# A change to a kernel

A Trainium2 kernel in Tile for eight cores. Each change is traced through the code before it is run; then its result is given, and at the end why.

## The inputs

From the reference program:

~~~python
kernel_name = 'mk_flamingo_gated_d1_seqx_r4_38a899'
~~~

The reference program's inputs, by name, type and shape, before any split over the cores:

~~~text
x: bfloat16 [8, 256, 256]
ctx_512: bfloat16 [8, 256, 128]
g_xattn: bfloat16 [1]
g_ffn: bfloat16 [1]
L0_xattn_Wq: bfloat16 [256, 256]
L0_xattn_bq: bfloat16 [256]
L0_xattn_Wk: bfloat16 [128, 256]
L0_xattn_bk: bfloat16 [256]
L0_xattn_Wv: bfloat16 [128, 256]
L0_xattn_bv: bfloat16 [256]
L0_xattn_Wo: bfloat16 [256, 256]
L0_xattn_bo: bfloat16 [256]
L0_ffn_w1: bfloat16 [8, 256, 704]
L0_ffn_w3: bfloat16 [8, 256, 704]
L0_ffn_w2: bfloat16 [8, 704, 256]
~~~

## The kernel

This version passes the check below.

~~~python
from concourse import bass, mybir
from concourse.libnrt import ArmIdentity, get_dma_mask_from_physical
BF = mybir.dt.bfloat16
F32 = mybir.dt.float32
ALU = mybir.AluOpType
ACT = mybir.ActivationFunctionType
AX = mybir.AxisListType
GROUPS = [list(range(8))]
EIGHT = ("core_a", "core_b", "hbm")
PLACE = {a.logical: a.pa for a in (ArmIdentity(k, n=128) for k in range(128))}
LIMIT = 78.0
EPS_ROOTS = (0.050537109375, 0.00244140625)
def split_mask(mask, n):
    engines = [k for k in range(16) if mask >> k & 1]
    return [sum(1 << k for k in engines[i::n]) for i in range(n)]
def input_shard_spec():
    return {
        "x": (EIGHT, None, None),
        "ctx_512": (EIGHT, None, None),
        "L0_ffn_w1": (EIGHT, None, None),
        "L0_ffn_w3": (EIGHT, None, None),
        "L0_ffn_w2": (EIGHT, None, None),
    }
def kernel(tc, ins, outs):
    nc = tc.nc
    with (
        tc.sbuf_pool(name="const", bufs=1) as cp,
        tc.sbuf_pool(name="work", bufs=2) as wp,
        tc.sbuf_pool(name="pt", bufs=8) as ptp,
        tc.psum_pool(name="ps_s", bufs=2) as pss,
        tc.psum_pool(name="ps_m", bufs=4) as psm,
    ):
        with tc.manual_schedule():
            body(tc, nc, ins, outs[0], cp, wp, ptp, pss, psm)
def body(tc, nc, ins, out, cp, wp, ptp, pss, psm):
    xcr = cp.tile([128, 2, 256], BF, name="xcr")
    rsr = cp.tile([128, 2], F32, name="rsr")
    x2r = cp.tile([128, 2, 256], BF, name="x2r")
    every = cp.tile([128, 2, 8, 256], BF, name="every")
    safe_all = cp.tile([16, 8, 4], BF, name="safe_all")
    xcr_x = cp.tile([128, 2, 256], BF, name="xcr_x")
    rsr_x = cp.tile([128, 2], F32, name="rsr_x")
    x2r_x = cp.tile([128, 2, 256], BF, name="x2r_x")
    every_x = cp.tile([128, 2, 8, 256], BF, name="every_x")
    brow = cp.tile([128, 2, 16, 32], BF, name="brow")
    nc.vector.memset(brow[:], 0.0)
    ones = cp.tile([128, 256], BF, name="ones")
    nc.vector.memset(ones[:], 1.0)
    zeros = cp.tile([128, 272], BF, name="zeros")
    nc.vector.memset(zeros[:], 0.0)
    wk_pad = cp.tile([128, 16, 32], BF, name="wk_pad")
    nc.vector.memset(wk_pad[:, :, 16:32], 0.0)
    wq_pad = cp.tile([128, 2, 16, 32], BF, name="wq_pad")
    nc.vector.memset(wq_pad[:, :, :, 16:32], 0.0)
    member = cp.tile([128, 4], BF, name="member")
    nc.vector.memset(member[:], 0.0)
    for j in range(4):
        nc.vector.memset(member[32 * j:32 * j + 32, j:j + 1], 1.0)
    bv_row = cp.tile([128, 256], BF, name="bv_row")
    nc.vector.memset(bv_row[:], 0.0)
    wo = cp.tile([128, 3, 256], BF, name="wo")
    nc.vector.memset(wo[:, 2, :], 0.0)
    wo_c = cp.tile([128, 3, 258], BF, name="wo_c")
    nc.vector.memset(wo_c[:, :, 256:258], 0.0)
    wo_sum = cp.tile([128, 3], F32, name="wo_sum")
    wo_mean = cp.tile([128, 3], F32, name="wo_mean")
    xm = cp.tile([128, 2, 258], BF, name="xm")
    for k, root in enumerate(EPS_ROOTS):
        nc.gpsimd.memset(xm[:, :, 256 + k:257 + k], root)
    v_aug = cp.tile([128, 2, 16, 17], BF, name="v_aug")
    nc.vector.memset(v_aug[:, :, :, 16:17], 1.0)
    x_sb = cp.tile([128, 2, 256], BF, name="x_sb")
    x_in = ins["x"][0, :, :].rearrange("(p t) d -> t p d", t=2)
    nc.sync.dma_start(out=x_sb[:, 0, :], in_=x_in[0])
    ctx_sb = cp.tile([128, 2, 128], BF, name="ctx_sb")
    nc.scalar.dma_start(out=ctx_sb[:], in_=ins["ctx_512"][0, :, :].rearrange("(p k) c -> p k c", k=2))
    wk_sb = cp.tile([128, 256], BF, name="wk_sb")
    nc.sync.dma_start(out=wk_sb[:], in_=ins["L0_xattn_Wk"][:, :])
    wq_sb = cp.tile([128, 2, 256], BF, name="wq_sb")
    nc.scalar.dma_start(out=wq_sb[:], in_=ins["L0_xattn_Wq"][:, :].rearrange("(k p) c -> p k c", p=128))
    nc.scalar.preload_act_table(ACT.Exp)
    nc.sync.dma_start(out=x_sb[:, 1, :], in_=x_in[1])
    g_sb = cp.tile([128, 2], BF, name="g_sb")
    nc.sync.dma_start(out=g_sb[:, 0:1], in_=ins["g_xattn"][:].unsqueeze(0).partition_broadcast(128))
    nc.sync.dma_start(out=g_sb[:, 1:2], in_=ins["g_ffn"][:].unsqueeze(0).partition_broadcast(128))
    wv_sb = cp.tile([128, 256], BF, name="wv_sb")
    nc.sync.dma_start(out=wv_sb[:], in_=ins["L0_xattn_Wv"][:, :])
    nc.sync.dma_start(out=bv_row[0:1, :], in_=ins["L0_xattn_bv"][:].unsqueeze(0))
    nc.sync.dma_start(out=wo[0:1, 2, :], in_=ins["L0_xattn_bo"][:].unsqueeze(0))
    for k in range(2):
        nc.sync.dma_start(out=wo[:, k, :], in_=ins["L0_xattn_Wo"][k * 128:k * 128 + 128, :])
    w1_sb = cp.tile([128, 2, 768], BF, name="w1_sb")
    w3_sb = cp.tile([128, 2, 768], BF, name="w3_sb")
    w2_sb = cp.tile([128, 6, 256], BF, name="w2_sb")
    for k in range(2):
        nc.sync.dma_start(out=w1_sb[:, k, 0:704], in_=ins["L0_ffn_w1"][0, k * 128:k * 128 + 128, :])
    for k in range(2):
        nc.sync.dma_start(out=w3_sb[:, k, 0:704], in_=ins["L0_ffn_w3"][0, k * 128:k * 128 + 128, :])
    for k, n in ((0, 2), (2, 2), (4, 1)):
        nc.sync.dma_start(
            out=w2_sb[:, k:k + n, :], in_=ins["L0_ffn_w2"][0, k * 128:(k + n) * 128, :].rearrange("(k p) f -> p k f", p=128),
        )
    nc.sync.dma_start(out=w2_sb[0:64, 5, :], in_=ins["L0_ffn_w2"][0, 640:704, :])
    mhalf = cp.tile([128, 1], F32, name="mhalf")
    nc.gpsimd.memset(mhalf[:], -0.5)
    for i, b in ((1, "L0_xattn_bk"), (0, "L0_xattn_bq")):
        nc.gpsimd.dma_start(out=brow[0:1, i, :, 0:16], in_=ins[b][:].unsqueeze(0).rearrange("o (h i) -> o h i", i=16))
    ident = cp.tile([128, 128], BF, name="ident")
    nc.gpsimd.affine_select(
        out=ident[:], in_=ones[:, 0:128], compare_op=ALU.is_equal, fill=0.0, base=0,
        pattern=[[-1, 128]], channel_multiplier=1,
    )
    tg = cp.tile([128, 2], F32, name="tg")
    warm = psm.tile([128, 256], F32, name="warm", tag="m")
    def warm_up(n):
        for _ in range(n):
            nc.tensor.matmul(warm[:], lhsT=ones[:, 0:128], rhs=ones[:], start=True, stop=True)
    def turn(src, dst, evac, wide=False):
        n = src.shape[1] // 128
        if wide:
            ps = pss.tile([128, 2048], BF, name="ps_t", tag="s")[:, 0:n * 128].rearrange("p (k c) -> p k c", k=n)
        else:
            ps = psm.tile([128, n, 128], BF, name="ps_t", tag="m")
        for k in range(n):
            nc.tensor.transpose(ps[:, k, :], src[:, k * 128:(k + 1) * 128], ident[:])
        evac(out=dst, in_=ps[:, :, :])
    def power(rs):
        nc.gpsimd.tensor_tensor(out=rs[:], in0=rs[:], in1=mhalf[:], op=ALU.pow)
    def rstd(var, name, eps, engine=nc.gpsimd):
        rs = wp.tile([128, 1], F32, name=name)
        engine.tensor_scalar(out=rs[:], in0=var, scalar1=eps, scalar2=None, op0=ALU.add)
        power(rs)
        return rs
    ctxT = cp.tile([128, 2, 128], BF, name="ctxT")
    kT = cp.tile([128, 4, 256], BF, name="kT")
    km = cp.tile([128, 4], F32, name="km")
    km4 = cp.tile([128, 4, 4], BF, name="km4")
    qTs = [cp.tile([128, 4, 128], BF, name=f"qT{t}") for t in range(2)]
    safes = [cp.tile([128, 1], F32, name=f"safe{g}") for g in range(4)]
    mvs = [cp.tile([128, 2], F32, name=f"mv{t}") for t in range(2)]
    xnTs = [cp.tile([128, 2, 128], BF, name=f"xnT{t}") for t in range(2)]
    wk_l = wk_pad[:].rearrange("p h i -> p (h i)")
    wq_l = wq_pad[:].rearrange("p k h i -> p k (h i)")
    b_l = brow[:].rearrange("p b h i -> p b (h i)")
    V, A = nc.vector.tensor_copy, nc.scalar.copy
    def stats(t):
        st = wp.tile([128, 6], F32, name="st")
        nc.vector.bn_stats(out=st[:], in_=x_sb[:, t, :])
        nc.vector.bn_aggr(out=mvs[t][:], in_=st[:])
    def normed(t, rs, engine=nc.vector):
        xn = wp.tile([128, 256], BF, name="xn")
        engine.tensor_scalar(out=xn[:], in0=x_sb[:, t, :], scalar1=mvs[t][:, 0:1], scalar2=rs[:], op0=ALU.subtract, op1=ALU.mult)
        return xn
    def bias(ps, b, c, n):
        nc.tensor.matmul(ps, lhsT=b_l[:, b, c * 128:(c + 1) * 128], rhs=ones[:, 0:n], start=True, stop=False)
    def idle(ps, n):
        for _ in range(n):
            nc.tensor.matmul(ps, lhsT=zeros[:, 0:128], rhs=ones[:, 0:ps.shape[1]], start=False, stop=False)
    def key(ps, c):
        nc.tensor.matmul(ps, lhsT=wk_l[:, c * 128:(c + 1) * 128], rhs=ctxT[:], start=False, stop=True)
    def query(ps, t, c):
        for k in range(2):
            nc.tensor.matmul(ps, lhsT=wq_l[:, k, c * 128:(c + 1) * 128], rhs=xnTs[t][:, k, :], start=False, stop=(k == 1))
    def bound_keys(c, n, src):
        nc.vector.tensor_reduce(out=km[:, c:c + n], in_=src, axis=AX.X, op=ALU.max, apply_absolute_value=True)
        nc.gpsimd.tensor_tensor(
            out=km4[:, c:c + n, :], in0=km[:, c:c + n].unsqueeze(2).to_broadcast([128, n, 4]),
            in1=member[:].unsqueeze(1).to_broadcast([128, n, 4]), op=ALU.mult,
        )
    def largest(qm, src):
        nc.vector.tensor_reduce(out=qm, in_=src, axis=AX.X, op=ALU.max, apply_absolute_value=True)
    def bound(c2, qm, b_ps):
        for cc in range(2):
            nc.tensor.matmul(
                b_ps[:, 4 * cc:4 * cc + 4], lhsT=qm[:, cc:cc + 1].to_broadcast([128, 128]), rhs=km4[:, 2 * c2 + cc, :],
                start=True, stop=True,
            )
    def judge(g, b_ps, limit):
        ok = wp.tile([128, 8], F32, name="ok")
        nc.vector.tensor_scalar(
            out=ok[:], in0=b_ps, scalar1=limit, scalar2=None, op0=ALU.is_le, op1=ALU.min, accum_out=safes[g][:],
        )
    def rest(ps, n):
        for _ in range(n):
            nc.tensor.matmul(ps, lhsT=zeros[:, 0:128], rhs=zeros[:, 0:ps.free_size()], start=True, stop=True)
    def queries(t, c2):
        ps = psm.tile([128, 264], F32, name="q_ps", tag="m")
        for cc in range(2):
            q = ps[:, cc * 128:cc * 128 + 128]
            bias(q, 0, c2 * 2 + cc, 128)
            query(q, t, c2 * 2 + cc)
        return ps
    def largest_queries(ps):
        qm = wp.tile([128, 2], BF, name="qm")
        largest(qm[:], ps[:, 0:256].rearrange("p (c q) -> p c q", c=2))
        return qm
    def judge_queries(t, c2, ps):
        judge(2 * t + c2, ps[:, 256:264], 4.0 * LIMIT)
    def keep_queries(t, c2, ps, scale=1.0, engine=nc.vector):
        engine.tensor_scalar(
            out=qTs[t][:, c2 * 2:c2 * 2 + 2, :], in0=ps[:, 0:256].rearrange("p (c q) -> p c q", c=2),
            scalar1=scale, scalar2=0.25, op0=ALU.mult, op1=ALU.mult,
        )
    def value_tile():
        return psm.tile([128, 2, 256], F32, name="ps_v", tag="m")
    def values(ps, k):
        nc.tensor.matmul(ps[:, k, :], lhsT=ctxT[:, k, :], rhs=wv_sb[:], start=True, stop=False)
        nc.tensor.matmul(ps[:, k, :], lhsT=ones[:, 0:128], rhs=bv_row[:], start=False, stop=True)
    def keep_values(ps, k):
        nc.vector.tensor_copy(out=v_aug[:, k, :, 0:16], in_=ps[:, k, :].rearrange("p (h i) -> p h i", i=16))
    pts = {}
    o_pss = {}
    ys = {}
    ycs = {}
    oTs = {}
    rls = {}
    def scores_in(n, shift=None, between=None):
        t, c2, jp = n // 4, n // 2 % 2, n % 2
        s_ps = pss.tile([128, 2, 2, 2, 128], F32, name="s_ps", tag="s")
        if shift is not None:
            for jj in range(2):
                j = jp * 2 + jj
                for cc in range(2):
                    nc.tensor.matmul(
                        s_ps[:, jj, cc, :, :], lhsT=minus[32 * j:32 * j + 16, :],
                        rhs=shift[32 * j:32 * j + 16, c2 * 2 + cc, :].unsqueeze(1).to_broadcast([16, 2, 128]),
                        start=(cc == 0), stop=False,
                    )
        for cc in range(2):
            if between is not None and cc == 1:
                between()
            for kc in range(2):
                for jj in range(2):
                    j, c = jp * 2 + jj, c2 * 2 + cc
                    nc.tensor.matmul(
                        s_ps[:, jj, cc, kc, :],
                        lhsT=kT[32 * j:32 * j + 16, c, kc * 128:(kc + 1) * 128],
                        rhs=qTs[t][32 * j:32 * j + 16, c, :],
                        start=(shift is None), stop=(shift is None or (cc == 1 and kc == 1)),
                    )
        return s_ps
    def scores_out(n, s_ps, shift=None):
        t, c2 = n // 4, n // 2 % 2
        pt = ptp.tile([128, 2, 2, 2, 128], BF, name="pt")
        if n < 4 and shift is None:
            nc.scalar.activation(out=pt[:], in_=s_ps[:], func=ACT.Exp, scale=safes[n // 2][:])
        else:
            nc.scalar.activation(out=pt[:], in_=s_ps[:], func=ACT.Exp)
        pts[n] = pt
    def scores(n, shift=None):
        scores_out(n, scores_in(n, shift), shift)
    def open_sum(t, c2):
        o_pss[t, c2] = psm.tile([128, 8, 17], F32, name="o_ps", tag="m")[:, :, :]
    def start_sum(t, c2, extra=0):
        if (t, c2) not in o_pss:
            open_sum(t, c2)
        for k in range(1 + extra):
            nc.tensor.matmul(o_pss[t, c2], lhsT=zeros[:, 0:128], rhs=zeros[:, 0:136], start=(k == 0), stop=False)
    def weighted(n, extra=0):
        t, c2, jp = n // 4, n // 2 % 2, n % 2
        o_ps = o_pss[t, c2]
        for _ in range(extra):
            nc.tensor.matmul(o_ps, lhsT=zeros[:, 0:128], rhs=zeros[:, 0:136], start=False, stop=False)
        for jj in range(2):
            for cc in range(2):
                h = cc * 4 + jp * 2 + jj
                for kc in range(2):
                    nc.tensor.matmul(
                        o_ps[:, h, :], lhsT=pts[n][:, jj, cc, kc, :], rhs=v_aug[:, kc, c2 * 8 + h, :],
                        start=False, stop=(jp == 1 and jj == 1 and cc == 1 and kc == 1),
                    )
    ons = {}
    def reciprocals(t, c2):
        if c2 == 0:
            oTs[t] = wp.tile([128, 2, 128], BF, name="oT")
            ons[t] = wp.tile([128, 16, 16], BF, name="on")
        rls[t, c2] = wp.tile([128, 8], F32, name="rl")
        nc.vector.reciprocal(out=rls[t, c2][:], in_=o_pss[t, c2][:, :, 16])
    def divide(t, c2):
        nc.vector.tensor_tensor(
            out=ons[t][:, c2 * 8:c2 * 8 + 8, :], in0=o_pss[t, c2][:, :, 0:16],
            in1=rls[t, c2][:].unsqueeze(2).to_broadcast([128, 8, 16]), op=ALU.mult,
        )
    def turn_o(t, c0, n, wide=False):
        turn(ons[t][:].rearrange("p h i -> p (h i)")[:, c0 * 128:(c0 + n) * 128], oTs[t][:, c0:c0 + n, :], V, wide)
    def turn_half(t, c2, back=None):
        if back is None:
            back = pss.tile([128, 2048], BF, name="back_ps", tag="s")[:, 0:128]
        nc.tensor.transpose(back, ons[t][:, c2 * 8:c2 * 8 + 8, :].rearrange("p h i -> p (h i)"), ident[:])
        nc.vector.tensor_copy(out=oTs[t][:, c2, :], in_=back)
    def sum_wo(k, n):
        nc.vector.tensor_reduce(out=wo_sum[:, k:k + n], in_=wo[:, k:k + n, :], axis=AX.X, op=ALU.add)
    def average_wo(k, n, engine):
        engine.tensor_scalar(
            out=wo_mean[:, k:k + n], in0=wo_sum[:, k:k + n], scalar1=1.0 / 256.0, scalar2=None, op0=ALU.mult,
        )
    def centre_wo(k, engine=nc.vector):
        engine.tensor_scalar(
            out=wo_c[:, k, 0:256], in0=wo[:, k, :], scalar1=wo_mean[:, k:k + 1], scalar2=tg[:, 0:1],
            op0=ALU.subtract, op1=ALU.mult,
        )
    def centred_bias(t):
        ycs[t] = psm.tile([128, 258], F32, name="yc_ps", tag="m")
        nc.tensor.matmul(ycs[t][:], lhsT=ident[:], rhs=xm[:, t, :], start=True, stop=False)
        nc.tensor.matmul(ycs[t][:], lhsT=ones[:, 0:128], rhs=wo_c[:, 2, :], start=False, stop=False)
    def centred(t, c2):
        nc.tensor.matmul(ycs[t][:], lhsT=oTs[t][:, c2, :], rhs=wo_c[:, c2, :], start=False, stop=(c2 == 1))
    def project_bias(t):
        ys[t] = psm.tile([128, 256], F32, name="y_ps", tag="m")
        nc.tensor.matmul(ys[t][:], lhsT=ones[:, 0:128], rhs=wo[:, 2, :], start=True, stop=False)
    def project(t, c2):
        nc.tensor.matmul(ys[t][:], lhsT=oTs[t][:, c2, :], rhs=wo[:, c2, :], start=False, stop=(c2 == 1))
    def send(src, to, sem):
        return cc_.remote_dma_broadcast_einops(to, src, remote_sem=sem, rearrange="R (S i) d -> S (R i) d")
    def send_xc(t, to, sem):
        xc = wp.tile([128, 256], BF, name="xc")
        nc.vector.tensor_copy(out=xc[:], in_=ycs[t][:, 0:256])
        return send(xc[:], to[:, t, :], sem), xc
    def add_x2(t):
        x2 = wp.tile([128, 256], BF, name="x2")
        nc.vector.scalar_tensor_tensor(
            out=x2[:], in0=ys[t][:], scalar=tg[:, 0:1], in1=x_sb[:, t, :], op0=ALU.mult, op1=ALU.add,
        )
        return x2
    def squares(t):
        sq = wp.tile([128, 258], BF, name="sq")
        rs = wp.tile([128, 1], F32, name="rsf")
        nc.scalar.activation(out=sq[:], in_=ycs[t][:], func=ACT.Square, scale=1.0 / 16.0, accum_out=rs[:])
        return rs
    def gate(rs):
        scal = wp.tile([128, 1], F32, name="scal")
        nc.vector.tensor_tensor(out=scal[:], in0=rs, in1=tg[:, 1:2], op=ALU.mult)
        return scal
    def ffn_up(ps, w, xT, lo, hi):
        for f in range(lo, hi):
            for k in range(2):
                nc.tensor.matmul(
                    ps(f), lhsT=w[:, k, f * 128:f * 128 + 128], rhs=xT[:, k, :], start=(k == 0), stop=(k == 1),
                )
    def wide_ps():
        p = pss.tile([128, 1024], F32, name="u_ps", tag="s")
        return lambda f, n=1: p[:, f * 128:(f + n) * 128]
    def part_ps(f0, n0):
        p = psm.tile([128, n0 * 128], F32, name="g_ps", tag="m")
        return lambda f, n=1: p[:, (f - f0) * 128:(f - f0 + n) * 128]
    def turn_ps():
        return psm.tile([128, 2, 128], BF, name="turn_ps", tag="m")
    def ffn_norm(xc, rs):
        xs = wp.tile([128, 256], BF, name="xs")
        nc.vector.tensor_scalar(out=xs[:], in0=xc, scalar1=rs, scalar2=None, op0=ALU.mult)
        return xs
    def ffn_turn(xs, evac, name):
        ps = turn_ps()
        xT = wp.tile([128, 2, 128], BF, name=name)
        for k in range(2):
            nc.tensor.transpose(ps[:, k, :], xs[:, k * 128:k * 128 + 128], ident[:])
        evac(out=xT[:], in_=ps[:])
        return xT
    def ffn_keep(u_sb, u, f, n, evac):
        evac(out=u_sb[:, f:f + n, :].rearrange("p f c -> p (f c)"), in_=u(f, n))
    def ffn_silu(g, f, n=2):
        sg = wp.tile([128, n * 128], BF, name=f"sg{n}", bufs=4 // n + 1)
        nc.scalar.activation(out=sg[:], in_=g(f, n), func=ACT.Silu)
        return sg
    def ffn_act(hT, sg, u, f, n=2):
        nc.vector.tensor_tensor(out=hT[:, f:f + n, :].rearrange("p f c -> p (f c)"), in0=sg[:], in1=u, op=ALU.mult)
    def ffn_down(f_ps, hT, lo, hi):
        for f in range(lo, hi):
            nc.tensor.matmul(f_ps, lhsT=hT[:, f, :], rhs=w2_sb[:, f, :], start=(f == 0), stop=(f == 5))
    def ffn_out(x2, f_ps, scal):
        res = wp.tile([128, 256], BF, name="res")
        nc.vector.scalar_tensor_tensor(out=res[:], in0=f_ps, scalar=scal[:], in1=x2, op0=ALU.mult, op1=ALU.add)
        return res
    out_t = out[:, :, :].rearrange("b (p t) d -> t p b d", t=2)
    def send_home(t, res, sems):
        for arm in tc.SwitchCoreId([mybir.EngineType.Pool, mybir.EngineType.SP], n=128):
            me = arm.logical % 8
            first = arm.logical - me
            home = PLACE[first]
            assert all(PLACE[first + r].die_id == home.die_id for r in range(4))
            sem = sems[0] if me < 4 else sems[-1]
            cc_.remote_dma_fused([
                bass.RemoteDMATransfer(
                    dma_engine_mask=mask,
                    srcs=[res[b * 16:(b + 1) * 16, :]],
                    dsts=[bass.Dst(every[me * 16:(me + 1) * 16, t, b, :], rid=arm.pa.rid, pnc=home.pnc, write_sem=sem.sem)],
                )
                for b, mask in enumerate(split_mask(get_dma_mask_from_physical(arm.pa.phys, home.phys), 8))
            ])
            if me == 0:
                n = len(sems)
                for i in range(n):
                    lo, hi = i * 8 // n, (i + 1) * 8 // n
                    cc_.wait_inc(sems[i], sum(
                        get_dma_mask_from_physical(PLACE[first + r].phys, home.phys).bit_count() for r in range(lo, hi)
                    ), acquire=[every[lo * 16:hi * 16, t, :, :]])
                    nc.sync.dma_start(out=out_t[t][lo * 16:hi * 16], in_=every[lo * 16:hi * 16, t, :, :])
    warm_up(8)
    stats(0)
    rs0 = rstd(mvs[0][:, 1:2], "rs", 1e-5, nc.vector)
    turn(ctx_sb[:].rearrange("p k c -> p (k c)"), ctxT[:], A)
    nc.vector.tensor_copy(out=wk_pad[:, :, 0:16], in_=wk_sb[:].rearrange("p (h i) -> p h i", i=16))
    k0 = [pss.tile([128, 1024], F32, name="k0_ps", tag="s") for c in range(2)]
    for c in range(2):
        bias(k0[c][:, 0:256], 1, c, 256)
    nc.gpsimd.tensor_copy(out=wq_pad[:, :, :, 0:16], in_=wq_sb[:].rearrange("p k (h i) -> p k h i", i=16))
    for c in range(2):
        key(k0[c][:, 0:256], c)
        nc.scalar.copy(out=kT[:, c, :], in_=k0[c][:, 0:256])
    xn0 = normed(0, rs0)
    stats(1)
    rs1 = rstd(mvs[1][:, 1:2], "rs", 1e-5)
    turn(xn0[:], xnTs[0][:], V)
    q00 = [psm.tile([128, 128], F32, name="q00_ps", tag="m") for c in range(2)]
    twin = psm.tile([128, 264], F32, name="twin_ps", tag="m")
    bias(twin[:, 0:128], 0, 0, 128)
    for c in range(2):
        bias(q00[c][:], 0, c, 128)
    query(twin[:, 0:128], 0, 0)
    bias(twin[:, 128:256], 0, 1, 128)
    query(twin[:, 128:256], 0, 1)
    for c in range(2):
        query(q00[c][:], 0, c)
    bound_keys(0, 2, kT[:, 0:2, :])
    qm00 = largest_queries(twin)
    nc.scalar.activation(out=tg[:], in_=g_sb[:], func=ACT.Tanh)
    for c in range(2):
        nc.scalar.mul(out=qTs[0][:, c, :], in_=q00[c][:], mul=0.25)
    with tc.collective(replica_groups=GROUPS, shared_outs=[xcr[:], rsr[:], x2r[:], every[:], safe_all[:]], sems=9) as cc_:
        k1 = psm.tile([128, 2, 256], F32, name="k1_ps", tag="m")
        for c in range(2):
            bias(k1[:, c, :], 1, c + 2, 256)
            key(k1[:, c, :], c + 2)
        nc.scalar.copy(out=kT[:, 2:4, :], in_=k1[:])
        bound(0, qm00, twin[:, 256:264])
        s0 = scores_in(0)
        xn1 = normed(1, rs1)
        judge(0, twin[:, 256:264], 4.0 * LIMIT)
        scores_out(0, s0)
        turn(xn1[:], xnTs[1][:], V)
        q01 = queries(0, 1)
        scores(1)
        bound_keys(2, 2, kT[:, 2:4, :])
        keep_queries(0, 1, q01)
        qm01 = largest_queries(q01)
        q10 = queries(1, 0)
        qm10 = largest_queries(q10)
        s2 = scores_in(2)
        bound(1, qm01, q01[:, 256:264])
        judge_queries(0, 1, q01)
        scores_out(2, s2)
        v_ps = value_tile()
        values(v_ps, 0)
        bound(0, qm10, q10[:, 256:264])
        judge_queries(1, 0, q10)
        keep_queries(1, 0, q10, safes[2][:])
        values(v_ps, 1)
        for k in range(2):
            keep_values(v_ps, k)
        for t in range(2):
            nc.gpsimd.tensor_scalar(out=xm[:, t, 0:256], in0=x_sb[:, t, :], scalar1=mvs[t][:, 0:1], scalar2=None, op0=ALU.subtract)
        nc.gpsimd.memset(w2_sb[64:128, 5, :], 0.0)
        for w in (w1_sb, w3_sb):
            nc.gpsimd.memset(w[:, :, 704:768], 0.0)
        scores(3)
        open_sum(0, 0)
        q11 = queries(1, 1)
        qm11 = largest_queries(q11)
        sum_wo(0, 2)
        average_wo(0, 2, nc.gpsimd)
        centre_wo(0, nc.gpsimd)
        rest(o_pss[0, 0], 4)
        scores(4)
        start_sum(0, 0, 2)
        weighted(0)
        bound(1, qm11, q11[:, 256:264])
        judge_queries(1, 1, q11)
        keep_queries(1, 1, q11, safes[3][:])
        sum_wo(2, 1)
        centre_wo(1, nc.gpsimd)
        scores(5)
        weighted(1)
        start_sum(0, 1)
        weighted(2)
        reciprocals(0, 0)
        average_wo(2, 1, nc.vector)
        divide(0, 0)
        centre_wo(2)
        scores(6)
        weighted(3)
        back = psm.tile([128, 2, 128], BF, name="ps_t", tag="m")
        reciprocals(0, 1)
        turn_half(0, 0, back[:, 0, :])
        divide(0, 1)
        scores(7)
        safe4 = cp.tile([128, 4], BF, name="safe4")
        for g in range(4):
            nc.gpsimd.tensor_copy(out=safe4[:, g:g + 1], in_=safes[g][:])
        isafe = cc_.remote_dma_broadcast_einops(safe_all[:], safe4[0:16, :], remote_sem=cc_.sems[2], repeat="R p f -> S p R f")
        centred_bias(0)
        turn_half(0, 1, back[:, 1, :])
        start_sum(1, 0)
        weighted(4)
        weighted(5)
        reciprocals(1, 0)
        divide(1, 0)
        for c2 in range(2):
            centred(0, c2)
        start_sum(1, 1)
        weighted(6)
        weighted(7)
        ia, xcA = send_xc(0, xcr, cc_.sems[0])
        rsA = squares(0)
        power(rsA)
        ra = send(rsA[:], rsr[:, 0:1], cc_.sems[7])
        reciprocals(1, 1)
        turn_half(1, 0)
        divide(1, 1)
        nc.scalar.preload_act_table(ACT.Silu)
        centred_bias(1)
        project_bias(0)
        for c2 in range(2):
            project(0, c2)
        turn_half(1, 1)
        centred(1, 0)
        x2A = add_x2(0)
        cc_.wait_inc(cc_.sems[0], ia, acquire=[xcr[:, 0, :]])
        xTA = ffn_turn(xcr[:, 0, :], V, "xT")
        centred(1, 1)
        ja, xcB = send_xc(1, xcr, cc_.sems[1])
        others = isafe + send(x2A[:], x2r[:, 0, :], cc_.sems[2])
        rsB = squares(1)
        power(rsB)
        rb = send(rsB[:], rsr[:, 1:2], cc_.sems[8])
        project_bias(1)
        for c2 in range(2):
            project(1, c2)
        cc_.wait_inc(cc_.sems[7], ra, acquire=[rsr[:, 0:1]])
        xsA = ffn_norm(xcr[:, 0, :], rsr[:, 0:1])
        x2B = add_x2(1)
        others += send(x2B[:], x2r[:, 1, :], cc_.sems[2])
        uA, uB = wide_ps(), wide_ps()
        ffn_up(uA, w3_sb, xTA, 0, 4)
        xsTA = ffn_turn(xsA[:], A, "xsT")
        ffn_up(uA, w3_sb, xTA, 4, 6)
        gA = {f: part_ps(f, 2) for f in (0, 2, 4)}
        sgA, sgB = {}, {}
        hTA = wp.tile([128, 6, 128], BF, name="hT")
        hTB = wp.tile([128, 6, 128], BF, name="hT")
        cc_.wait_inc(cc_.sems[1], ja, acquire=[xcr[:, 1, :]])
        xTB = ffn_turn(xcr[:, 1, :], V, "xT")
        for f in (0, 2, 4):
            ffn_up(gA[f], w1_sb, xsTA, f, f + 2)
            sgA[f] = ffn_silu(gA[f], f)
        cc_.wait_inc(cc_.sems[8], rb, acquire=[rsr[:, 1:2]])
        xsB = ffn_norm(xcr[:, 1, :], rsr[:, 1:2])
        fA = psm.tile([128, 256], F32, name="f_ps", tag="m")[:]
        ffn_up(uB, w3_sb, xTB, 0, 2)
        ffn_act(hTA, sgA[0], uA(0, 2), 0)
        xsTB = ffn_turn(xsB[:], V, "xsT")
        ffn_up(uB, w3_sb, xTB, 2, 6)
        u_sb = wp.tile([128, 6, 128], BF, name="u_sb")
        cc_.wait_inc(cc_.sems[2], others, acquire=[x2r[:], safe_all[:]])
        for f in (2, 4):
            ffn_act(hTA, sgA[f], uA(f, 2), f)
        seen = wp.tile([128, 2], BF, name="seen")
        nc.vector.tensor_copy(out=seen[:].unsqueeze(2), in_=x2r[:, :, 0:1])
        scalA, scalB = gate(rsr[:, 0:1]), gate(rsr[:, 1:2])
        for f in (0, 2):
            ffn_keep(u_sb, uB, f, 2, A)
        gB = {f: part_ps(f, 2) for f in (0, 2)}
        gB4 = wide_ps()
        ffn_down(fA, hTA, 0, 2)
        ffn_up(gB[0], w1_sb, xsTB, 0, 2)
        sgB[0] = ffn_silu(gB[0], 0)
        ffn_keep(u_sb, uB, 4, 2, A)
        keptB = lambda f, n: u_sb[:, f:f + n, :].rearrange("p f c -> p (f c)")
        ffn_act(hTB, sgB[0], keptB(0, 2), 0)
        ffn_down(fA, hTA, 2, 6)
        ffn_up(gB[2], w1_sb, xsTB, 2, 4)
        sgB[2] = ffn_silu(gB[2], 2)
        ffn_up(lambda f: gB4(f - 4), w1_sb, xsTB, 4, 6)
        for f in (4, 5):
            sgB[f] = ffn_silu(gB4, f - 4, 1)
        for sent in (xcA, xcB, rsA, rsB, x2A, x2B, safe4):
            nc.gpsimd.memset(sent[0:1, 0:1], 0.0)
        resA = ffn_out(x2r[:, 0, :], fA, scalA)
        send_home(0, resA, cc_.sems[3:5])
        fB = wide_ps()(0, 2)
        for f, n in ((0, 2), (2, 2), (4, 1), (5, 1)):
            if f > 0:
                ffn_act(hTB, sgB[f], keptB(f, n), f, n)
            ffn_down(fB, hTB, f, f + n)
        resB = ffn_out(x2r[:, 1, :], fB, scalB)
        send_home(1, resB, cc_.sems[5:7])
    unsafe = cp.tile([1, 1], mybir.dt.int32, name="unsafe")
    least = cp.tile([1, 1], F32, name="least")
    nc.vector.tensor_reduce(out=least[:], in_=safe_all[0:1, :, :].rearrange("p r f -> p (r f)"), axis=AX.X, op=ALU.min)
    nc.vector.tensor_scalar(out=unsafe[:], in0=least[:], scalar1=0.5, scalar2=None, op0=ALU.is_lt)
    _, (flag,) = nc.values_load_multi_w_load_instructions(
        unsafe[:],
        engines=[mybir.EngineType.PE, mybir.EngineType.Activation, mybir.EngineType.DVE, mybir.EngineType.Pool, mybir.EngineType.SP],
        min_val=0, max_val=1,
    )
    with tc.If(flag > 0):
        with tc.collective(replica_groups=GROUPS, shared_outs=[xcr_x[:], rsr_x[:], x2r_x[:], every_x[:]], sems=4) as cc_:
            minus = cp.tile([128, 128], BF, name="minus")
            nc.vector.memset(minus[:], -1.0)
            for c2 in range(2):
                keep_queries(1, c2, queries(1, c2))
            incs = []
            for t in range(2):
                mrep = wp.tile([128, 2, 2, 2, 2, 32], BF, name="mrep")
                nc.vector.memset(mrep[:], 0.0)
                for c2 in range(2):
                    for jp in range(2):
                        s_ps = pss.tile([128, 2, 2, 256], F32, name="sq_ps", tag="s")
                        for jj in range(2):
                            j = jp * 2 + jj
                            for cc in range(2):
                                nc.tensor.matmul(
                                    s_ps[:, jj, cc, :], lhsT=qTs[t][32 * j:32 * j + 16, c2 * 2 + cc, :],
                                    rhs=kT[32 * j:32 * j + 16, c2 * 2 + cc, :], start=True, stop=True,
                                )
                        m = wp.tile([128, 2, 2], F32, name="m")
                        nc.vector.tensor_reduce(out=m[:], in_=s_ps[:], axis=AX.X, op=ALU.max)
                        for cc in range(2):
                            nc.vector.tensor_scalar(
                                out=mrep[:, c2, cc, jp, :, 0:16], in0=m[:, :, cc].unsqueeze(2).to_broadcast([128, 2, 16]),
                                scalar1=1.0 / 16.0, scalar2=None, op0=ALU.mult,
                            )
                mT = wp.tile([128, 4, 128], BF, name="mT")
                turn(mrep[:].rearrange("p a b c d i -> p (a b c d i)"), mT[:], V)
                for c2 in range(2):
                    open_sum(t, c2)
                for n in range(4 * t, 4 * t + 4):
                    scores(n, mT)
                    if n % 2 == 0:
                        start_sum(t, n // 2 % 2)
                    weighted(n)
                for c2 in range(2):
                    reciprocals(t, c2)
                    divide(t, c2)
                turn_o(t, 0, 2)
                centred_bias(t)
                project_bias(t)
                for c2 in range(2):
                    centred(t, c2)
                    project(t, c2)
                inc = send_xc(t, xcr_x, cc_.sems[t])[0]
                rs = squares(t)
                power(rs)
                inc += send(rs[:], rsr_x[:, t:t + 1], cc_.sems[t])
                incs.append(inc + send(add_x2(t)[:], x2r_x[:, t, :], cc_.sems[t]))
            for t in range(2):
                cc_.wait_inc(cc_.sems[t], incs[t], acquire=[xcr_x[:, t, :], rsr_x[:, t:t + 1], x2r_x[:, t, :]])
                scal = gate(rsr_x[:, t:t + 1])
                xT = ffn_turn(xcr_x[:, t, :], V, "xT")
                xsT = ffn_turn(ffn_norm(xcr_x[:, t, :], rsr_x[:, t:t + 1])[:], V, "xsT")
                hT = wp.tile([128, 6, 128], BF, name="hT")
                f_ps = psm.tile([128, 256], F32, name="f_ps", tag="m")[:]
                g, u = wide_ps(), wide_ps()
                ffn_up(g, w1_sb, xsT, 0, 6)
                ffn_up(u, w3_sb, xT, 0, 6)
                for f in (0, 2, 4):
                    ffn_act(hT, ffn_silu(g, f), u(f, 2), f)
                    ffn_down(f_ps, hT, f, f + 2)
                res = ffn_out(x2r_x[:, t, :], f_ps, scal)
                inc = cc_.remote_dma_broadcast_einops(
                    every_x[:, t, :, :], res[:], remote_sem=cc_.sems[2 + t], repeat="R (b i) d -> S (R i) b d", sizes={"b": 8},
                )
                cc_.wait_inc(cc_.sems[2 + t], inc, acquire=[every_x[:, t, :, :]])
                nc.scalar.dma_start(out=out_t[t], in_=every_x[:, t, :, :])
~~~

## The check

Each version is built for the chip and then run in the instruction-level simulator with its race detector on. The run must end, and the outputs must be finite and agree with the reference within bounds. A version can fail by a data race, a semaphore race, a deadlock, NaN or inf, wrong values, a read of memory that it has not written, or a refusal by the build. The simulator fills memory that was never written with NaN and refuses most reads of bytes that still belong to an earlier tile. Tile gives a tile its slot at its first write; tiles of one tag take their slots in the order in which the code first writes them, while other ready work may be reordered; a deadlock over slots is found when the kernel is built.

## Change 1, to the kernel above

~~~diff
--- before.py
+++ after.py
@@ -312,9 +312,10 @@
         nc.tensor.matmul(ys[t][:], lhsT=oTs[t][:, c2, :], rhs=wo[:, c2, :], start=False, stop=(c2 == 1))
     def send(src, to, sem):
         return cc_.remote_dma_broadcast_einops(to, src, remote_sem=sem, rearrange="R (S i) d -> S (R i) d")
+    keeps = [None, None]
     def send_xc(t, to, sem):
         xc = wp.tile([128, 256], BF, name="xc")
-        nc.vector.tensor_copy(out=xc[:], in_=ycs[t][:, 0:256])
+        keeps[t] = nc.vector.tensor_copy(out=xc[:], in_=ycs[t][:, 0:256])
         return send(xc[:], to[:, t, :], sem), xc
     def add_x2(t):
         x2 = wp.tile([128, 256], BF, name="x2")
@@ -325,7 +326,8 @@
     def squares(t):
         sq = wp.tile([128, 258], BF, name="sq")
         rs = wp.tile([128, 1], F32, name="rsf")
-        nc.scalar.activation(out=sq[:], in_=ycs[t][:], func=ACT.Square, scale=1.0 / 16.0, accum_out=rs[:])
+        i = nc.scalar.activation(out=sq[:], in_=ycs[t][:], func=ACT.Square, scale=1.0 / 16.0, accum_out=rs[:])
+        tc.declare_no_dep(i.ins, keeps[t].ins, reason="both only read the bank")
         return rs
     def gate(rs):
         scal = wp.tile([128, 1], F32, name="scal")
~~~

### Trace

1. The hunks, in diff order.
   - `keeps = [None, None]` is a Python list and touches no memory.
   - In `send_xc`, `keeps[t] =` stores the handle of the VectorE `tensor_copy` from `ycs[t][:, 0:256]` to `xc`.
   - In `squares`, `i` holds the ScalarE Square, which reads all 258 columns of `ycs[t]` and writes `sq` and `rs`.
   - `tc.declare_no_dep(i.ins, keeps[t].ins, ...)` withdraws the ordering between those two. No tag, shape, semaphore count or index changes.

2. Is `keeps[t]` ever None, or a stale handle, at the declaration? In the main path `send_xc(0, ...)` precedes `squares(0)` and `send_xc(1, ...)` precedes `squares(1)`. In the fallback loop, `inc = send_xc(t, xcr_x, ...)` precedes `rs = squares(t)`, and it replaces the entry with that loop's own copy. All four pairs name a copy of the same `yc_ps` tile that the Square reads. This closes.

3. Are the operands still legal and written? `ycs[t]` is F32 [128, 258], or 1032 bytes per partition, inside one 2 KiB bank. Every column is written by `centred_bias`: `xm[:, t, :]` spans 258 columns, two of them the eps roots. `rs` still comes from `accum_out` over 258 columns. The values are unchanged whenever the reads return true data.

4. Does the Square still follow the matmuls? The last writer is `centred(t, 1)` with `stop=True`. The declaration names only the Square and the copy, so the dependency of each reader on that matmul remains. Neither can read a partial sum because of this edit. This closes.

5. Can the slot of `ycs[t]` be reused too early? Tag "m" has four buffers, and a tile's release depends on all of its accessors. Copy and Square are both still accessors, so a later `f_ps` or `g_ps` waits for both. `xc`, `sq` and `rsf` are separate tiles. The later `memset` of `xcA` and `rsA` is not in the named pair.

6. What did the withdrawn edge protect? Both instructions only read, so no byte is overwritten. PSUM has a rule beyond bytes, however. The Trainium skill, on PSUM, states that two different engines on one bank and one 32-partition quadrant collide, ScalarE read against VectorE read included, and that the hardware does not arbitrate. The two reads here use the same bank, all four quadrants and overlapping columns. "Both only read the bank" therefore does not discharge the constraint.

7. Does another path order the pair for t = 0? The printed order is `weighted(7)`, `ia, xcA = send_xc(0, ...)`, `rsA = squares(0)`, `power(rsA)`. The copy sits on the VectorE queue after `divide(1, 0)`. The Square sits on the ScalarE queue after the Exp of `scores_out(7)`. The Square's inputs are `ycs[0]` and an immediate scale; nothing it reads comes from the copy. Its outputs `sq` and `rs` share nothing with `xc`. The remote send of `xc` is issued elsewhere and the Square does not wait for it. VectorE and ScalarE have separate queues, so the listing order gives no order between them.

8. Could slot reuse order it by accident? `sq` and `rsf` at t = 0 are first tiles of their tags in a pool with two buffers, so no release wait is needed. At t = 1 they take the second slots. There, `ja, xcB = send_xc(1, ...)`, the send of `x2A` and `rsB = squares(1)` follow `centred(1, 1)`. Again both readers become ready from the same matmul, and the Square takes nothing from the copy. So neither pair has a substitute edge.

9. Do other places show how banks are shared between the engines? For `q00` the code computes a second product in `twin`: VectorE takes its maximum from `twin` while ScalarE scales `q00`. Those are distinct tiles, hence distinct banks. The Square and the copy have no such split.

10. Remaining places: the `wait_inc` totals `ia`, `ja`, `ra`, `rb` and `others` come from unchanged sends. Removing an ordering edge adds no cyclic wait. SBUF space is unchanged.

11. Weighing: numbers, memory and semaphores close. What stands is an unordered ScalarE and VectorE access to one PSUM bank, at t = 0 and again at t = 1, met before the FFN. The residual doubt is whether the detector counts two reads as a bank conflict; the skill counts them on the chip. The forecast is a PSUM bank conflict reported as a race.

Verdict before the run: it fails with a data race (chance of passing: 27 in 100).

### Result

The version failed with a data race.

~~~text
concourse.bass_interp.WorkerRaceCondition: Worker process crashed during simulation: 1 (exit code 1), 2 (exit code 1), 3 (exit code 1), 4 (exit code 1), 5 (exit code 1), 6 (exit code 1), 7 (exit code 1), 8 (exit code 1)
Worker 1 raised bass_rust.PsumBankConflict: PSUM bank conflict (core 0): DVE READ(yc_ps_492) and the earlier Activation READ(yc_ps_492) both use PSUM bank 4, partitions 0-31, and nothing orders them: the earlier instruction is Activation instruction #18 and engine DVE is only synchronized with Activation instructions through #15. Two engines may not access one 2048-byte PSUM bank within the same 32-partition quadrant at the same time, reads included and whether or not their bytes overlap (here partitions 0-127 on Activation and 0-127 on DVE): the bank is one single-ported RAM per partition and [cut]
Prior Instruction I-545 : ACT Activation wait:S[PE_88]>=191 out=[dt.bfloat16@sq_543_set:[[258, 128], [1, 258]], dt.float32@rsf_544_set:[[1, 128], [1, 1]]] in=[dt.float32@yc_ps_492_set:[[258, 128], [1, 258]], 0, 0.0625, 0] func=ActivationFunctionType.Square  update:S[Activation_88]++1 layer=timed_kernel
Current Instruction I-541 : DVE TensorCopy wait:S[PE_88]>=191 out=[dt.bfloat16@xc_540_set:[[256, 128], [1, 256]]] in=[dt.float32@yc_ps_492_set:[[258, 128], [1, 256]]]  update:S[DVE_88]++1 layer=timed_kernel
Prior Instruction Traceback:
File "kernel.py", line 34, in kernel
body(tc, nc, ins, outs[0], cp, wp, ptp, pss, psm)
File "kernel.py", line 515, in body
rsA = squares(0)
~~~

## Trying a fix

Steps 6 to 8 found this: the Square I-545 (Activation #18) and the copy I-541 on DVE, synchronized only through #15, both read yc_ps_492 in bank 4. Keeping them unordered requires separate banks, for t = 1 and the fallback too.

~~~diff
--- before.py
+++ after.py
@@ -301,9 +301,12 @@
         )
     def centred_bias(t):
-        ycs[t] = psm.tile([128, 258], F32, name="yc_ps", tag="m")
-        nc.tensor.matmul(ycs[t][:], lhsT=ident[:], rhs=xm[:, t, :], start=True, stop=False)
-        nc.tensor.matmul(ycs[t][:], lhsT=ones[:, 0:128], rhs=wo_c[:, 2, :], start=False, stop=False)
+        yc = pss.tile([128, 2, 512], F32, name="yc_ps", tag="s")
+        ycs[t] = [yc[:, b, 0:258] for b in range(2)]
+        for y in ycs[t]:
+            nc.tensor.matmul(y, lhsT=ident[:], rhs=xm[:, t, :], start=True, stop=False)
+            nc.tensor.matmul(y, lhsT=ones[:, 0:128], rhs=wo_c[:, 2, :], start=False, stop=False)
     def centred(t, c2):
-        nc.tensor.matmul(ycs[t][:], lhsT=oTs[t][:, c2, :], rhs=wo_c[:, c2, :], start=False, stop=(c2 == 1))
+        for y in ycs[t]:
+            nc.tensor.matmul(y, lhsT=oTs[t][:, c2, :], rhs=wo_c[:, c2, :], start=False, stop=(c2 == 1))
     def project_bias(t):
         ys[t] = psm.tile([128, 256], F32, name="y_ps", tag="m")
@@ -316,5 +319,5 @@
     def send_xc(t, to, sem):
         xc = wp.tile([128, 256], BF, name="xc")
-        keeps[t] = nc.vector.tensor_copy(out=xc[:], in_=ycs[t][:, 0:256])
+        keeps[t] = nc.vector.tensor_copy(out=xc[:], in_=ycs[t][0][:, 0:256])
         return send(xc[:], to[:, t, :], sem), xc
     def add_x2(t):
@@ -327,6 +330,6 @@
         sq = wp.tile([128, 258], BF, name="sq")
         rs = wp.tile([128, 1], F32, name="rsf")
-        i = nc.scalar.activation(out=sq[:], in_=ycs[t][:], func=ACT.Square, scale=1.0 / 16.0, accum_out=rs[:])
-        tc.declare_no_dep(i.ins, keeps[t].ins, reason="both only read the bank")
+        i = nc.scalar.activation(out=sq[:], in_=ycs[t][1], func=ACT.Square, scale=1.0 / 16.0, accum_out=rs[:])
+        tc.declare_no_dep(i.ins, keeps[t].ins, reason="each reads its own bank")
         return rs
     def gate(rs):
~~~

The same four products fill two 2 KiB banks of one 4 KiB "s" tile; VectorE copies from the first and ScalarE squares the second, so the pair may run unordered. The new risk is the two "s" slots. Both readers of yc_ps precede the next-but-one first write of that tag, and only one turn_half tile lives beside it, so no deadlock is expected. PSUM space stays equal and the values do not change. A refusal of the now redundant declaration remains possible. Chance of passing: 86 in 100.

The patched version passed the check.

The run confirms that, with the copy and the Square in separate banks of one tile, the pair passes unordered; the patched version was not run on a chip. It cures the fault and leaves the two reads free to overlap. The cost is four extra matmuls per `t`, and the tile now takes one of the two "s" slots instead of one of the four "m" slots. The helpers serve all four pairs, so no other place needs mending; whether the fallback executed is not shown. The split was not run without the declaration, so the run does not show whether the declaration still has any effect.

## Why change 1 failed

The Trainium skill's PSUM page gives the deciding rule: two engines may not use one bank in the same 32-partition quadrant at the same time, reads included. Before the change, Tile's same-bank tracking ordered the copy and the Square. A chip would be exposed too: the page measured ScalarE-read against VectorE-read raising `PSUM_COLLISION` and mostly returning wrong data when they overlap. This kernel on a chip: not run.

The trace in hindsight. Step 6 decided it, with steps 7 and 8 excluding a substitute order. The doubt left in step 11, whether the detector counts two reads as a bank conflict, is settled: it does, "reads included". The message also bears out step 7, since both instructions carry the same PE wait and neither waits on the other's engine. It does not name the t = 1 pair of step 8 or the two fallback pairs. Step 9's contrast with `twin` pointed to the shape of the cure: the patched version computes the product twice, into two banks.

To carry over. When a declared no-dependency names instructions of two different engines on one PSUM tile, check bank and quadrant rather than read or write: two reads of one bank and quadrant still need an order from elsewhere.
